# A change to a kernel

A Trainium2 kernel in raw Bass. Each change is traced through the code before it is run; then its result is given, and at the end why.

## The inputs

From the reference program:

~~~python
kernel_name = 'mk_sandwich_d1_jaxref_r4_2db92d'
_drawn_inputs = setup_inputs
def setup_inputs(seed: int=0):
    np.random.seed(seed)
    _w = jnp.asarray
    def _L0_attn_setup():
        import jax, jax.numpy as jnp
        import numpy as np
        DIM = 256
        EPS = 1e-05
        def _layernorm(x, w, b):
            mu = jnp.mean(x, axis=-1, keepdims=True)
            var = jnp.mean(jnp.square(x - mu), axis=-1, keepdims=True)
            return (x - mu) * jax.lax.rsqrt(var + EPS) * w + b
        key = jax.random.key(seed)
        ks = jax.random.split(key, 7)
        C = DIM
        x = jax.random.normal(ks[0], (4, 1024, C), dtype=jnp.float32)
        norm_w = jnp.ones((C,), dtype=jnp.float32)
        norm_b = jnp.zeros((C,), dtype=jnp.float32)
        s = 1.0 / np.sqrt(C)
        qkv_w = jax.random.uniform(ks[1], (3 * C, C), dtype=jnp.float32, minval=-s, maxval=s)
        qkv_b = jax.random.uniform(ks[2], (3 * C,), dtype=jnp.float32, minval=-s, maxval=s)
        proj_w = jax.random.uniform(ks[3], (C, C), dtype=jnp.float32, minval=-s, maxval=s)
        proj_b = jax.random.uniform(ks[4], (C,), dtype=jnp.float32, minval=-s, maxval=s)
        return {'x': x, 'norm_w': norm_w, 'norm_b': norm_b, 'qkv_w': qkv_w, 'qkv_b': qkv_b, 'proj_w': proj_w, 'proj_b': proj_b}
    _L0_attn_in = _L0_attn_setup()
    def _L0_ffn_setup():
        import jax, jax.numpy as jnp
        import numpy as np
        B, M, D = (4, 512, 256)
        N, P = (64, 32)
        key = jax.random.key(seed)
        k1, k2, k3, k4 = jax.random.split(key, 4)
        x = jax.random.normal(k1, (B, M, D), dtype=jnp.float32)
        phi = jax.random.normal(k2, (D, N, P), dtype=jnp.float32) * (1.0 / np.sqrt(D))
        W = jax.random.normal(k3, (N, D, D), dtype=jnp.float32) * (1.0 / np.sqrt(D))
        b = jax.random.normal(k4, (N, D), dtype=jnp.float32) * 0.01
        return {'x': x, 'phi': phi, 'W': W, 'b': b}
    _L0_ffn_in = _L0_ffn_setup()
    _d = {'L0_attn_x': _L0_attn_in['x'], 'L0_attn_norm_w': _L0_attn_in['norm_w'], 'L0_attn_norm_b': _L0_attn_in['norm_b'], 'L0_attn_qkv_w': _L0_attn_in['qkv_w'], 'L0_attn_qkv_b': _L0_attn_in['qkv_b'], 'L0_attn_proj_w': _L0_attn_in['proj_w'], 'L0_attn_proj_b': _L0_attn_in['proj_b'], 'L0_ffn_phi': _L0_ffn_in['phi'], 'L0_ffn_W': _L0_ffn_in['W'], 'L0_ffn_b': _L0_ffn_in['b']}
    _x0 = _d['L0_attn_x']
    _d['L0_attn_x'] = jax.random.normal(jax.random.fold_in(jax.random.key(seed), 1), (2, 2048, 256), dtype=_x0.dtype)
    del _x0
    return _d
def setup_inputs(seed=0):
    import zlib
    import numpy as np
    out = dict(_drawn_inputs(seed))
    spreads = {'L0_attn_norm_w': (1.0, 0.2), 'L0_attn_norm_b': (0.0, 0.1)}
    factors = {'L0_attn_proj_b': 8.0, 'L0_ffn_b': 8.0}
    for name, (base, spread) in spreads.items():
        noise = np.random.default_rng([zlib.crc32(name.encode()), seed]).standard_normal(out[name].shape)
        drawn = base * np.exp(spread * noise) if base else spread * noise
        out[name] = jnp.asarray(drawn.astype(out[name].dtype))
    for name, factor in factors.items():
        out[name] = (out[name] * factor).astype(out[name].dtype)
    return out
~~~

## The kernel

This version passes the check below. Parts that the changes do not touch are left out, as marked.

~~~python
import math
from contextlib import ExitStack
import concourse.bass as bass
from concourse import mybir
F32 = mybir.dt.float32
F16 = mybir.dt.float16
I32 = mybir.dt.int32
ALU = mybir.AluOpType
ACT = mybir.ActivationFunctionType
AX_X = mybir.AxisListType.X
AX_XY = mybir.AxisListType.XY
P = 128
# ... lines 13 to 31 left out
class Count:
    def __init__(self, eng, sem):
        self.eng, self.sem, self.base, self.n = eng, sem, 0, 0
    def add(self, ins):
        ins.then_inc(self.sem, 1)
        self.n += 1
        return ins
    def wait(self):
        self.eng.wait_ge(self.sem, self.base + self.n)
    def wait_apart(self):
        wait_apart(self.eng, self.sem, self.base + self.n)
    def enter(self, i, per):
        self.outer = (self.base, self.n, per)
        self.base, self.n = self.base + self.n + i * per, 0
    def leave(self, turns):
        base, n, per = self.outer
        assert self.n == per, (self.n, per)
        self.base, self.n = base + n + turns * per, 0
def build(nc, x, norm_w, norm_b, qkv_w, qkv_b, proj_wT, proj_b, phi, ffn_w, ffn_bT, out):
    B, T, C = x.shape
    N, D, _ = ffn_w.shape
    NP = phi.shape[1] * phi.shape[2]
    Q = phi.shape[2]
    NJ = T // P
# ... lines 56 to 58 left out
    NT = NP // P
# ... lines 60 to 72 left out
    with ExitStack() as ctx:
# ... lines 74 to 86 left out
        r_y = sb("r_y", [P, B * NT * C])
# ... lines 88 to 101 left out
        yf = r_y[:, :].rearrange("p (b t c) -> p b t c", b=B, t=NT)
        yl0 = r_y[:, :].bitcast(F16).rearrange("p (b t h c) -> p b t h c", b=B, t=NT, h=2)[:, :, :, 0, :]
        yh0 = r_1[:, 4096:6160].bitcast(F16).rearrange("p (b t c) -> p b t c", b=B, t=NT // 2)
        yhl1 = r_xn[:, 4096:8208].bitcast(F16).rearrange("p (t b c) -> p b t c", b=B, t=NT // 2)
        def yh(b, t):
            return yh0[:, b, t, 0:C + 1] if t < NT // 2 else yhl1[:, b, t - NT // 2, 0:C + 1]
        def yl(b, t):
            return yl0[:, b, t] if t < NT // 2 else yhl1[:, b, t - NT // 2, YC:YC + C]
# ... lines 110 to 143 left out
        eT1 = r_xn[:, 2048:4096].bitcast(F16).rearrange("p (h t m) -> p h t m", h=2, t=NT)
# ... lines 145 to 149 left out
        eT0 = a.take(2048, F16).rearrange("p (h t m) -> p h t m", h=2, t=NT)
# ... lines 151 to 170 left out
        wmx, wtop, bmx = sm.take(NT // 2 + 1), sm.take(1), sm.take(1)
# ... lines 172 to 176 left out
        ymx = sm.take(NT)
# ... lines 178 to 183 left out
        mvC = sm.take(4).rearrange("p (w s) -> p w s", w=2)
        tl = sm.take(16).rearrange("p (w s) -> p w s", w=2)
        te = sm.take(6).rearrange("p (w s) -> p w s", w=2)
# ... lines 187 to 189 left out
        psM = ctx.enter_context(nc.psum_tensor("psM", [P, 2048], F32))
        bk = [psM[:, i * 512:(i + 1) * 512] for i in range(4)]
# ... lines 192 to 197 left out
        dve_own, pool_own = sem("dve_own"), sem("pool_own")
# ... lines 199 to 232 left out
        stats_read = sem("stats_read")
        last_ready = sem("last_ready")
        l_done, m1_ready, m0_ready = sem("l_done"), sem("m1_ready"), sem("m0_ready")
# ... lines 236 to 241 left out
        eh_ready, el_ready = [sem(f"eh_ready{b}") for b in range(B)], [sem(f"el_ready{b}") for b in range(B)]
# ... lines 243 to 245 left out
        eps_ready, var_ready, fin_ready = sem("eps_ready"), sem("var_ready"), sem("fin_ready")
# ... lines 247 to 259 left out
        H_BANKS = [bk[0], bk[1], psL_[0], psL_[1], psL_[2], psL_[3], bk[2], bk[3], bk[0], bk[1], psL_[0], psL_[1], psL_[2], bk[2], bk[2], bk[2]]
        H_AFTER = [0, 0, 0, 0, 0, 0, 0, 0, 2, 4, 6, 8, 10, 14, 28, 30]
        base = E1[:, 0:512].rearrange("p (w c) -> p w c", w=2)
        last_fo = E1[:, 512:1024].rearrange("p (w c) -> p w c", w=2)
        last_u = E1[:, 1024:1536].rearrange("p (w c) -> p w c", w=2)
        FOLD = [bk[w][:, 288:288 + EP * GJ] for w in range(2)]
        X1_AT = {0: 0, 2: 1, 4: 2, 6: 3, 8: 4, 10: 5, 11: 6, 12: 7}
        X1_AFTER = [0, 1, 0, 3, 2, 5, 6, 4]
        X1_BANK = [bk[3 - j // 4 % 2].bitcast(F16) for j in X1_AT]
        block = ctx.enter_context(nc.Block())
        @block.sync
        def _(sp):
# ... lines 272 to 298 left out
            sp.dma_start(Wx, w_v[NT - 1]).then_inc(W2_loaded, 16)
            for w in range(2):
                sp.dma_start(byx[:, w], b_v[NT - 2 + w]).then_inc(b23_loaded, 16)
            def load_d(j):
                sp.dma_start(dB, d_dram[bass.ds(j, 1)].rearrange("j p g m -> p (j g m)")).then_inc(dB_loaded, 16)
            def block_io(nb, last):
                for j in range(NJ):
                    store_d(nb, j)
                    if last and j == 9:
# ... lines 308 to 315 left out
                    if j % 4 == 3 and not last:
                        sp.wait_ge(W_max, (nb - 1) * TB + (q + 1))
                        sp.dma_start(Wx, w_v[bass.ds((nb - 1) * TB + (q + NT // 2 - 1), 1)].rearrange(
# ... lines 319 to 323 left out
            with sp.Fori(1, NB - 1) as nb:
# ... lines 325 to 327 left out
            sp.dma_start(Wz, w_v[NT - 1]).then_inc(W3_loaded, 16)
# ... lines 329 to 350 left out
            with sp.Fori(3, NJ) as j:
# ... lines 352 to 357 left out
            for b in (1, 0):
                sp.wait_ge(last_ready, 2 - b)
                sp.dma_start(out_v[:, b, NJ - 1, :], last_fo[:, 1 - b, :]).then_inc(out_stored[1 - b], 16)
# ... lines 361 to 363 left out
        def _(pool):
# ... lines 365 to 372 left out
            own.wait()
            nc.gpsimd.affine_select(out=ident[:, :], in_=ident[:, :], compare_op=ALU.not_equal, fill=1.0,
                                    base=0, pattern=[[-1, P]], channel_multiplier=1).then_inc(pool_const, 1)
# ... lines 376 to 378 left out
            def fold_weights():
                own.add(nc.gpsimd.memset(w_fold[:, :], 0.0))
                own.add(nc.gpsimd.memset(fmask, 0.0))
                own.wait()
                for q in range(EP):
                    own.add(nc.gpsimd.affine_select(out=w_fold[:, :].rearrange("p (q r) -> p q r", q=EP),
                                                    in_=w_fold[:, :].rearrange("p (q r) -> p q r", q=EP),
                                                    compare_op=ALU.not_equal, fill=1.0, base=-Q * q,
                                                    pattern=[[0, EP], [-1, Q]], channel_multiplier=1))
                    own.wait()
                    own.add(nc.gpsimd.memset(fmask[q * Q:(q + 1) * Q, q, :], 1.0))
                    own.wait()
# ... lines 391 to 394 left out
            def x_terms(g):
# ... lines 396 to 401 left out
                own.add(nc.gpsimd.tensor_scalar(e2, mvx[:, b, tn, 1], 1.0 + EPS, EPS * EPS, ALU.mult, ALU.add))
                own.wait()
                own.add(rsqrt(r1[:, b, tn], e2))
                own.add(nc.gpsimd.tensor_scalar(nm, mvx[:, b, tn, 0], -1.0, 0.0, ALU.mult, ALU.add))
                own.wait()
                nc.gpsimd.tensor_tensor(n1[:, b, tn], nm, r1[:, b, tn], ALU.mult).then_inc(n1_ready, 1)
            def residual_terms(b):
# ... lines 409 to 411 left out
                own.add(nc.gpsimd.tensor_scalar(e1, mvx[:, b, :, 1], EPS, 1.0, ALU.add, ALU.mult))
                own.add(nc.gpsimd.tensor_scalar(nm, mvx[:, b, :, 0], -1.0, 0.0, ALU.mult, ALU.add))
                own.wait()
                own.add(rsqrt(r0[:, b], e1))
                own.wait()
                nc.gpsimd.tensor_tensor(n0[:, b], nm, r0[:, b], ALU.mult).then_inc(r0_ready, 1)
# ... lines 418 to 422 left out
            nc.gpsimd.tensor_scalar(ident16, ident, 1.0, 0.0, ALU.mult, ALU.add).then_inc(ident16_ready, 1)
            fold_weights()
            def y_terms(b, p):
# ... lines 426 to 431 left out
                own.add(nc.gpsimd.tensor_scalar(e, ssq[:, b, t2], 1.0 / C, EPS, ALU.mult, ALU.add))
                own.wait()
                rsqrt(ry[:, b, t2], e).then_inc(ry_ready, 1)
            def x3_terms(b, p):
# ... lines 436 to 442 left out
                own.add(nc.gpsimd.tensor_scalar(e, mv2[:, b, t2, 1], EPS, X_SCALE ** -2, ALU.add, ALU.mult))
                own.add(nc.gpsimd.tensor_scalar(nm, mv2[:, b, t2, 0], -1.0, 0.0, ALU.mult, ALU.add))
                own.wait()
                own.add(rsqrt(r3[:, b, t2], e))
                own.wait()
                nc.gpsimd.tensor_tensor(n3[:, b, t2], nm, r3[:, b, t2], ALU.mult).then_inc(r3_ready, 1)
            def x3_lo(b, p):
                t2 = slice(2 * p, 2 * p + 2)
                pool.wait_ge(x3h_ready, X_AT[b, p] + 1)
                nc.gpsimd.tensor_tensor(x3n[:, b, t2, 1, :], xy[:, b, t2, :], x3n[:, b, t2, 0, :],
                                        ALU.subtract).then_inc(x3l_ready, 1)
# ... lines 454 to 462 left out
            own.add(nc.gpsimd.tensor_tensor(ny.rearrange("p (b j) -> p b j", b=B), n0, ry, ALU.mult))
# ... lines 464 to 467 left out
            def lo_second(j):
                pool.wait_ge(eh_ready[0], 2 * j + 2)
                nc.gpsimd.tensor_tensor(eT0[:, 1, 8:16, :].rearrange("p t m -> p (t m)"), ET0[:, 1024:2048],
                                        eT0[:, 0, 8:16, :].rearrange("p t m -> p (t m)"), ALU.subtract).then_inc(el_pool, 1)
            def mean(b, seq):
                t = tl[:, 1 - b, :]
                wait_apart(pool, u_copied, seq + 1)
                nc.gpsimd.tensor_scalar(t[:, 2:3], t[:, 0:1], -1.0 / C, 0.0, ALU.mult, ALU.add).then_inc(mean_ready, 1)
            def finish(b, j, seq, n):
                w = 1 - b
                t = tl[:, w, :]
                wait_apart(pool, usq_ready, seq + 3)
                own.add(nc.gpsimd.tensor_scalar(t[:, 4:5], t[:, 3:4], 1.0 / C, t[:, 1:2], ALU.mult, ALU.add))
                own.wait()
                own.add(rsqrt(t[:, 5:6], t[:, 4:5]))
                own.wait()
                own.add(nc.gpsimd.tensor_tensor(t[:, 6:7], t[:, 5:6], t[:, 2:3], ALU.mult))
                own.wait()
                own.add(nc.gpsimd.tensor_tensor(t[:, 7:8], ny[:, bass.ds(j + b * NJ, 1)], t[:, 6:7], ALU.add))
                own.wait_apart()
                own.add(nc.gpsimd.tensor_scalar(fz[:, w, :], u[:, w, :], t[:, 5:6], t[:, 7:8], ALU.mult, ALU.add))
                own.wait()
                wait_apart(pool, out_stored[w], 16 * n + 16)
                nc.gpsimd.tensor_tensor(fo[:, w, :], fz[:, w, :],
                                        xres[:, b, bass.ds(j, 1), :].rearrange("p j c -> p (j c)"),
                                        ALU.add).then_inc(fin_ready, 1)
            def last_rsqrt(b):
                w = 1 - b
                pool.wait_ge(eps_ready, w + 1)
                pool.wait_ge(var_ready, w + 1)
# ... lines 498 to 503 stand in the diff
                finish(1, j, 2 * j, j)
                mean(0, 2 * j + 1)
            with pool.Fori(0, NJ - 2) as j:
                own.enter(j, 10)
                comb_pool(j)
# ... lines 509 to 515 stand in the diff
        @block.scalar
        def _(act):
            act.dma_start(pb_rows[Q - 1:Q], proj_b.rearrange("(o c) -> o c", o=1)).then_inc(rows_loaded, 16)
            act.dma_start(bT[:, :, :], ffn_bT.rearrange("(k p) n -> p k n", p=P)).then_inc(rows_loaded, 16)
            act.sem_inc(d_copied, 2)
            act.sem_inc(ysum_ready, 2)
            def copy(o, i, scale=1.0):
                return nc.scalar.activation(o, i, ACT.Copy, scale=scale)
            def bias_rows():
                act.wait_ge(brow_done, 1)
                copy(b_rows, bk[1][0:N, 0:C]).then_inc(brow_ready, 1)
                act.wait_ge(brow_ready, 1)
                act.dma_start(b_dram, b_rows.unsqueeze(1).broadcast_to([N, Q, C])).then_inc(b_stored, 16)
            def xhat(t):
                b, j = t // NJ, t % NJ
                act.wait_ge(n1_ready, GROUP_OF[b, j] + 1)
                if t >= 4:
                    act.wait_ge(xh_used, t - 3)
                nc.scalar.activation(xbuf[:, t % 4, 0:C - 1], xres[:, b, j, 0:C - 1], ACT.Identity,
                                     bias=n1[:, b, j:j + 1], scale=r1[:, b, j:j + 1]).then_inc(xh_ready, 1)
            def xT_copy(p):
                b, j = 2 * p // NJ, 2 * p % NJ
                act.wait_ge(xh_used, 2 * p + 2)
                copy(xx[:, 1 - b, j:j + 2], bk[2 + p % 2][:, :].rearrange("p (j c) -> p j c", j=2)).then_inc(xT_evac, 1)
            def weights_copy():
                act.wait_ge(wprod_done, 1)
                copy(G, bk[0][:, :].rearrange("p (k c) -> p k c", k=K)).then_inc(wprod_evac, 1)
                act.wait_ge(wprod_done, 2)
                copy(U, bk[1][:, :].rearrange("p (k c) -> p k c", k=K)).then_inc(wprod_evac, 1)
            def S_copy(b):
# ... lines 546 to 580 left out
            def xd_hi(p):
                act.wait_ge(xd_turned, p + 1)
                copy(xxT[:, 1, 2 * p:2 * p + 2, 0].rearrange("p j k t -> p j (k t)"),
                     bk[3][:, :].rearrange("p (j c) -> p j c", j=2)).then_inc(xdh_ready, 1)
# ... lines 585 to 587 left out
            def tanh(nb, j):
                act.wait_ge(d_done, nb * NJ + (j + 1))
                act.wait_ge(s_split, nb * NJ + (j + 1))
                nc.scalar.activation(tF[:, j % 2, :], bk[j % 2][:, :], ACT.Tanh, scale=khalf).then_inc(t_ready, 1)
            def d_copy(nb, j):
                act.wait_ge(d_stored[j % 2], nb * (32 * NJ) + (64 * (j // 2) + 16))
                copy(dS[:, j % 2, :], bk[j % 2][:, :]).then_inc(d_copied, 1)
            def token_sums_copy():
                act.wait_ge(xs_done, 1)
                for b in range(B):
                    copy(xsum[:, b], bk[2 + b][:, :]).then_inc(xs_copied, 1)
            def half_sums_copy():
                act.wait_ge(xhalf_done, 1)
                copy(xhalf, bk[2][:, 0:K * B]).then_inc(xhalf_ready, 1)
# ... lines 602 to 651 left out
            def block_act(nb, last):
                for j in range(NJ):
                    tanh(nb, j)
                    d_copy(nb, j)
                    if j % 4 == 2 and not last:
# ... lines 657 to 659 left out
                    if last and j - 2 in X1_AT:
                        x1_copy(X1_AT[j - 2])
                    if last and j in (5, 7, 9, 11):
                        y_hi((j - 5) // 2)
                if last:
                    y_hi(4)
                    y_hi(5)
            with act.Fori(1, NB - 1) as nb:
# ... lines 668 to 680 left out
            def expo(b, j, g):
                c = slice(512 * g, 512 * g + 512)
                src = logits_at(j) if b else E0
                w = 1 - b
                if b:
                    act.wait_ge(l_added, 4 * j + g + 1)
                nc.scalar.activation(E[b][:, c], src[:, c], ACT.Exp, bias=ebias[:, w, g:g + 1],
                                     scale=kap[:, 0:1]).then_inc(E_ready[b], 1)
            def exps(b, j, first):
                if b and not first:
                    act.wait_ge(ET_ready[1], 2 * j)
                act.wait_ge(m1_ready if b else m0_ready, j + 1)
                for g in range(GJ):
                    expo(b, j, g)
            def his(b, j):
                if b:
                    act.wait_ge(comb_done, 2 * j - 1)
                else:
                    act.wait_ge(comb_done, 2 * j)
                hi(b, j, 0)
                hi(b, j, 1)
            def eps_square(b, z, done):
                nc.scalar.activation(tl[:, 1 - b, 1:2], z, ACT.Square, scale=epsc).then_inc(done, 1)
            def u_copy(b, seq):
                w = 1 - b
                act.wait_ge(comb_done, seq + 1)
                act.wait_ge(fin_ready, seq + 1)
                nc.scalar.activation(u[:, w, :], bk[3 - b][:, 0:C], ACT.Copy, accum_out=tl[:, w, 0:1])
                eps_square(b, bk[3 - b][:, C:C + 1], u_copied)
            def u_square(b, seq):
                w = 1 - b
                act.wait_ge(mean_ready, seq + 1)
# ... lines 713 to 718 stand in the diff
                exps(0, j, False)
                his(1, j)
                u_square(1, 2 * j - 2)
                u_copy(0, 2 * j - 1)
                his(0, j)
                u_square(0, 2 * j - 1)
            slots_out_act(1)
            slots_out_act(3)
            exps(1, 0, True)
            act.wait_ge(m0_ready, 1)
            for g in range(GJ):
                expo(0, 0, g)
            y_hi(6)
            hi(1, 0, 0)
            hi(1, 0, 1)
            y_hi(7)
# ... lines 735 to 742 stand in the diff
        @block.vector
        def _(dve):
            own = Count(dve, dve_own)
            V = nc.vector
            dve.sem_inc(s_split, 2)
            dve.sem_inc(slots_evac, 4)
            dve.sem_inc(usq_ready, 2)
            dve.sem_inc(y_out, 2)
            for i in range(2):
                dve.sem_inc(d_stored[i], 16)
                dve.sem_inc(out_stored[i], 16)
            V.memset(xbuf[:, :, C - 1:C], 1.0).then_inc(ones_ready, 1)
            def stats(g):
                b, j, n = X_GROUPS[g]
                dve.wait_ge(x_loaded[g], 16)
                if g >= 2:
                    dve.wait_ge(stats_x, g - 1)
                for i in range(n):
                    own.add(V.bn_stats(stat[:, g % 2, i, :], xres[:, b, j + i, :]))
                own.wait()
                for i in range(n):
                    ins = V.bn_aggr(mvx[:, b, j + i, :], stat[:, g % 2, i, :])
                ins.then_inc(stats_x, 1)
            def bias_columns():
                for s in range(KS):
                    own.add(V.tensor_tensor_reduce(junk[:, s, :], w_raw[:, s, :], bbc, 1.0, 0.0, ALU.mult, ALU.add,
                                                   bcol[:, s:s + 1]))
            def weight_scale():
                dve.wait_ge(par_loaded, 16 * N_PAR)
                own.add(V.tensor_tensor(w_aug, w_raw, wbc.unsqueeze(1).broadcast_to([P, KS, C]), ALU.mult))
            def centre_projection():
                own.add(V.tensor_reduce(wm, wpT, AX_X, ALU.add))
                own.wait()
                own.add(V.tensor_scalar(wm, wm, 1.0 / C, None, ALU.mult))
                own.wait()
                V.tensor_tensor(wpT, wpT, wm.unsqueeze(2).broadcast_to([P, K, C]), ALU.subtract).then_inc(wprime_ready, 1)
            def proj_bias():
# ... lines 780 to 782 left out
                own.wait()
                own.add(V.tensor_scalar(pbm[P - Q:P, 1:2], pbm[P - Q:P, 0:1], 1.0 / C, None, ALU.mult))
                own.wait()
                own.add(V.tensor_scalar(pb_rows, pb_rows, pbm[P - Q:P, 1:2], None, ALU.subtract))
# ... lines 787 to 789 left out
            def primed_weights():
                own.wait()
                own.add(V.tensor_tensor(w_aug[:, :, 0:C - 1], w_aug[:, :, 0:C - 1],
                                        w_aug[:, :, C - 1:C].broadcast_to([P, KS, C - 1]), ALU.subtract))
                own.wait()
# ... lines 795 to 810 left out
            def pow2_scale(i, top, least, done):
                c = slice(i, i + 1)
                own.add(V.tensor_scalar(gm[:, c], top, least, None, ALU.max))
                own.wait()
                own.add(V.tensor_scalar(gm[:, c].bitcast(I32), gm[:, c].bitcast(I32), 0x7F800000, None, ALU.bitwise_and))
                own.wait()
                own.add(V.tensor_scalar(isg[:, c], gm[:, c], 2.0 ** -TOP_EXP, None, ALU.mult))
                own.wait()
# ... lines 819 to 824 left out
            V.tensor_reduce(gm[0:1, 0:1], bk[0][0:1, 0:P], AX_X, ALU.max).then_inc(phi_top, 1)
            dve.wait_ge(phi_spread, 1)
            pow2_scale(0, bk[0][:, C:C + 1], 2.0 ** -100, phi_scale)
            dve.wait_ge(phi_scale, 1)
            own.add(V.tensor_scalar(kap[:, 0:1], isg[:, 0:1], 1.0 / X_SCALE, None, ALU.mult))
            own.add(V.tensor_scalar(kap[:, 1:2], isg[:, 0:1], -1.0 / X_SCALE, None, ALU.mult))
            own.add(V.tensor_scalar(khalf, isg[:, 0:1], 0.5 / X_SCALE, None, ALU.mult))
# ... lines 832 to 834 left out
            for k in range(K):
                for src, c in phi_quadrants(k):
                    own.add(V.tensor_scalar(phs[:, 0, k, c].rearrange("p (t c) -> p t c", c=Q), src, sg[:, 0:1], None, ALU.mult))
            own.wait()
            for k in range(K):
                for src, c in phi_quadrants(k):
                    ins = V.scalar_tensor_tensor(phs[:, 1, k, c].rearrange("p (t c) -> p t c", c=Q), src, sg[:, 0:1],
                                                 phs[:, 0, k, c].rearrange("p (t c) -> p t c", c=Q), ALU.mult, ALU.subtract)
            ins.then_inc(phi_split, 1)
            def add_x(b, p):
# ... lines 845 to 849 left out
                for t in range(2):
                    V.scalar_tensor_tensor(xy[:, b, 2 * p + t, :], xres[:, b, 2 * p + t, :], r0[:, b, 2 * p + t:2 * p + t + 1],
                                           bank[:, t], ALU.mult, ALU.add).then_inc(y_added, 1)
            def split(nb, j):
                dve.wait_ge(t_ready, nb * NJ + (j + 1))
                dve.wait_ge(slots_used, nb * NJ + (j + 1))
                own.add(V.tensor_scalar(thl[:, j % 2, 0], tF[:, j % 2], S_SCALE, None, ALU.mult))
                own.wait()
                V.scalar_tensor_tensor(thl[:, j % 2, 1], tF[:, j % 2], S_SCALE, thl[:, j % 2, 0],
                                       ALU.mult, ALU.subtract).then_inc(s_split, 1)
            def residual(b, p):
                dve.wait_ge(ry_ready, Y_AT[b, p] + 1)
                for t in (2 * p, 2 * p + 1):
                    own.add(V.scalar_tensor_tensor(xres[:, b, t, :], xy[:, b, t, :], ry[:, b, t:t + 1],
                                                   xres[:, b, t, :], ALU.mult, ALU.add))
            def stats_x2(b, p):
                i = X_AT[b, p]
                own.wait()
# ... lines 868 to 871 left out
                own.wait()
# ... lines 873 to 875 left out
            def xd_diff(p):
# ... lines 877 to 880 left out
                V.tensor_tensor(xd[:, o2], xy[:, 0, t2, :], xy[:, 1, t2, :], ALU.subtract).then_inc(xd_ready, 1)
            def xd_lo(p):
                dve.wait_ge(xdh_ready, p + 1)
                V.tensor_tensor(xxT[:, 1, 2 * p:2 * p + 2, 1].rearrange("p j k t -> p j (k t)"),
                                bk[3][:, :].rearrange("p (j c) -> p j c", j=2),
                                xxT[:, 1, 2 * p:2 * p + 2, 0].rearrange("p j k t -> p j (k t)"),
                                ALU.subtract).then_inc(xdl_ready, 1)
# ... lines 888 to 901 left out
            def block_dve(nb, last):
                for j in range(1, NJ):
                    split(nb, j)
                    if j % 4 == 2:
                        y_bias((nb - 1) * TB + j // 4, j // 4, bk[2 + j // 4 % 2], by[:, j // 4 % 2],
                               b_loaded[j // 4 % 2], (nb - 1) * (8 * TB) + (16 * (j // 8) + 16))
                    if j % 4 == 1 and not last:
                        weight_max((nb - 1) * TB + j // 4)
                    if last and j == 1:
                        weight_max((NB - 2) * TB)
                        top_of()
                    if last and j == 4:
                        top_scale(bk[3][:, 0:EP])
                    if last and j in (6, 8, 10, 12):
                        y_lo((j - 6) // 2)
                if not last:
# ... lines 918 to 923 left out
            def top_of():
                dve.wait_ge(ysum_ready, 2 + NT // 2)
                own.add(V.tensor_reduce(pm[:, 1:2], ymx[:, 0:NT // 2], AX_X, ALU.max))
                dve.wait_ge(W_max, NT // 2 + 1)
                own.add(V.tensor_reduce(wtop, wmx, AX_X, ALU.max))
                own.wait()
                own.add(V.tensor_tensor(pm[:, 1:2], pm[:, 1:2], bmx, ALU.max))
                own.wait()
                own.add(V.scalar_tensor_tensor(pm[:, 1:2], wtop, float(T * C), pm[:, 1:2], ALU.mult, ALU.max))
                own.wait()
                own.add(V.transpose(topT, pm[:, 1:2].broadcast_to([P, Q])))
                own.wait()
                own.add(V.tensor_reduce(top4[:, EP:EP + 1], topT, AX_X, ALU.max))
                own.wait()
                V.tensor_scalar(top4[:, 0:EP], fmask[:, :, 0], top4[:, EP:EP + 1], None, ALU.mult).then_inc(top_masked, 1)
            def top_scale(folded):
                dve.wait_ge(top_folded, 1)
                own.add(V.tensor_reduce(top4[:, EP:EP + 1], folded, AX_X, ALU.max))
                own.wait()
                pow2_scale(1, top4[:, EP:EP + 1], 2.0 ** -100, scale_ready)
                dve.wait_ge(scale_ready, 1)
                V.tensor_scalar(epsc, sg[:, 1:2], math.sqrt(EPS), 2.0 ** 37, ALU.mult, ALU.min).then_inc(all_scales, 1)
            def slots_out(nb, halves, first=False):
                dve.wait_ge(slots_used, nb * NJ + (NJ + 2))
                if first:
                    dve.wait_ge(xhalf_ready, 1)
                for i in halves:
                    k, b = i // 2, i % 2
                    V.tensor_scalar(slT[:, k, :, b, :],
                                    psL[:, i * 512:(i + 1) * 512].rearrange("p (n q) -> p n q", q=Q),
                                    (0.5 - b) / (X_SCALE * S_SCALE), xhalf[:, i:i + 1],
                                    ALU.mult, ALU.add).then_inc(slots_evac, 1)
# ... lines 956 to 966 left out
            def y_lo(i):
# ... lines 968 to 970 left out
                if h < 2:
                    V.scalar_tensor_tensor(yl0[:, b, t4], yf[:, b, t4, :], sg[:, 1:2], yh0[:, b, t4, 0:C],
                                           ALU.mult, ALU.subtract).then_inc(yl_ready, 1)
                else:
                    u4 = slice(4 * h - 8, 4 * h - 4)
                    V.scalar_tensor_tensor(yhl1[:, b, u4, YC:YC + C], yf[:, b, t4, :], sg[:, 1:2], yhl1[:, b, u4, 0:C],
                                           ALU.mult, ALU.subtract).then_inc(yl_ready, 1)
            split(1, 0)
            slots_out(0, range(2 * K), True)
            with dve.Fori(1, NB - 1) as nb:
                own.enter(nb - 1, NJ)
                block_dve(nb, False)
                own.leave(NB - 2)
            block_dve(NB - 1, True)
            def lo(b, j, half):
                dve.wait_ge(eh_ready[b], 2 * j + 1 + half)
                V.tensor_tensor(eT[b][:, 1, 8 * half:8 * half + 8, :].rearrange("p t m -> p (t m)"),
                                ET[b][:, 1024 * half:1024 * half + 1024],
                                eT[b][:, 0, 8 * half:8 * half + 8, :].rearrange("p t m -> p (t m)"),
                                ALU.subtract).then_inc(el_ready[b], 1)
            def turn(b, j, half):
                dve.wait_ge(E_ready[b], 4 * j + 2 * half + 2)
                g2 = slice(2 * half, 2 * half + 2)
                V.transpose(ET[b].rearrange("p (t g r) -> p g t r", g=GJ, r=Q)[:, g2],
                            E[b].rearrange("p (g t c) -> p g t c", g=GJ, c=Q)[:, g2]).then_inc(ET_ready[b], 1)
            def turns(b, j):
                dve.wait_ge(eh_ready[b], 2 * j)
                if b:
                    dve.wait_ge(el_ready[1], 2 * j)
                else:
                    dve.wait_ge(el_ready[0], j)
                    dve.wait_ge(el_pool, j)
            def l_max(j, g):
                dve.wait_ge(l_done, 4 * j + g + 1)
                own.add(V.tensor_reduce(lmax[:, 0, g:g + 1], logits_at(j)[:, 512 * g:512 * g + 512], AX_X, ALU.max))
            def mask(w, done):
                V.tensor_tensor(fmax[:, w], lmax[:, w].unsqueeze(1).broadcast_to([P, EP, GJ]), fmask,
                                ALU.mult).then_inc(done, 1)
            def mask1():
                own.wait()
                mask(0, m1_masked)
            def mask0(j):
                dve.wait_ge(l_added, 4 * j + 4)
                mask(1, m0_masked)
            def add_max(j, g):
                c = slice(512 * g, 512 * g + 512)
                V.tensor_tensor_reduce(E0[:, c], logits_at(j)[:, c], dB[:, c], 1.0, -3.0e38, ALU.add, ALU.max,
                                       lmax[:, 1, g:g + 1]).then_inc(l_added, 1)
            def exp_bias(w, j, bank, folded, done):
                dve.wait_ge(folded, j + 1)
# ... lines 1021 to 1031 stand in the diff
                add_max(j, 0)
                add_max(j, 1)
                exp_bias(0, j, FOLD[1], m1_folded, m1_ready)
                if first:
                    y_lo(7)
                add_max(j, 2)
                add_max(j, 3)
                mask0(j)
                lo(0, j - 1, 0)
                turns(1, j)
                turn(1, j, 0)
                exp_bias(1, j, FOLD[0], m0_folded, m0_ready)
# ... lines 1044 to 1052 stand in the diff
            l_max(0, 2)
            y_lo(5)
            slots_out(NB - 1, (0, 2))
            l_max(0, 3)
            mask1()
            dve.wait_ge(dB_loaded, 16)
            for g in range(GJ):
                add_max(0, g)
            mask0(0)
            exp_bias(0, 0, psL_[3][:, 0:EP * GJ], m1_folded, m1_ready)
            y_bias3(0)
            y_bias3(1)
            for i in range(2):
                dve.wait_ge(d_stored[i], 64 * (NB * NJ // 2) + 16)
            turn(1, 0, 0)
            y_bias3(2)
            exp_bias(1, 0, FOLD[0], m0_folded, m0_ready)
            y_bias3(3)
            turn(1, 0, 1)
            dve.wait_ge(yp_done, NB * TB)
# ... lines 1073 to 1094 stand in the diff
                V.bn_stats(stat[:, 0, w, :], bk[3 - b][:, 0:C]).then_inc(stats_read, 1)
                dve.wait_ge(stats_read, 1 + w)
                V.bn_aggr(mvC[:, w, :], stat[:, 0, w, :]).then_inc(var_ready, 1)
            dve.wait_ge(ET_ready[1], 2 * NJ)
            last_base(1)
            last_base(0)
            lo(0, NJ - 1, 1)
            last_tail(1)
            last_out(1)
            last_tail(0)
            last_out(0)
        @block.tensor
        def _(pe):
            mm = nc.tensor.matmul
            pe.sem_inc(slots_used, 2)
            pe.wait_ge(pool_const, 1)
            def bias_rows():
                pe.wait_ge(rows_loaded, 32)
                for k in range(K):
                    ins = mm(bk[1][0:N, k * P:(k + 1) * P], bT[:, k, :], ident[:, :], start=True, stop=True)
                ins.then_inc(brow_done, 1)
            def weight_products():
                pe.wait_ge(wprime_ready, 1)
                wq, wk, wv = w_aug[:, 0:K], w_aug[:, K:2 * K], w_aug[:, 2 * K:3 * K]
                for i in range(K):
                    for k in range(K):
                        ins = mm(bk[0][:, i * C:(i + 1) * C], wk[:, k, i * P:(i + 1) * P], wq[:, k, :], start=(k == 0), stop=(k == K - 1))
                ins.then_inc(wprod_done, 1)
                for i in range(K):
                    for k in range(K):
# ... lines 1125 to 1127 left out
                        ins = mm(bk[1][:, i * C:(i + 1) * C], wv[:, k, i * P:(i + 1) * P], wpT[:, k, :], start=(k == 0), stop=(k == K - 1))
                ins.then_inc(wprod_done, 1)
            def s_tile(t):
# ... lines 1131 to 1139 left out
                for k in range(K):
                    o = t % 2 * C + k * P
                    ins = nc.tensor.transpose(bk[2 + p % 2][:, o:o + P], xbuf[:, t % 4, k * P:(k + 1) * P], ident[:, :])
                ins.then_inc(xh_used, 1)
            def phi_turn():
                pe.wait_ge(phi_max, 1)
                pe.wait_ge(wprod_evac, 1)
                nc.tensor.transpose(bk[0][0:1, 0:P], pm[:, 0:1], ident[:, :]).then_inc(phi_row, 1)
            def phi_broadcast():
                pe.wait_ge(phi_top, 1)
                mm(bk[0][:, C:C + 1], one_row, gm[0:1, 0:1], start=True, stop=True).then_inc(phi_spread, 1)
# ... lines 1151 to 1183 left out
            for i in range(WARM):
                mm(bk[0][:, 0:P], ident[:, :], ident[:, :], start=True, stop=True)
# ... lines 1186 to 1201 left out
            def turn_xd(p):
# ... lines 1203 to 1207 left out
                for t in range(2):
                    for k in range(K):
                        o = t * C + k * P
                        ins = nc.tensor.transpose(bk[3][:, o:o + P], xd[:, 2 * (p % 2) + t, k * P:(k + 1) * P], ident[:, :])
# ... lines 1212 to 1215 left out
            def d_tile(nb, j):
                pe.wait_ge(d_copied, nb * NJ + (j + 1))
                for k in range(K):
                    for hx, hp in ((0, 0), (0, 1), (1, 0)):
                        ins = mm(bk[j % 2][:, :].rearrange("p (q m) -> p q m", q=EP), xxT[:, 1, j, hx, k, :],
# ... lines 1221 to 1234 left out
            def y_product(yb_, q, last):
                if last and q:
                    pe.wait_ge(x1_copied, (0, 2, 4, 7)[q])
                if last and q == 1:
# ... lines 1239 to 1243 left out
                for b in range(B):
                    for k in range(K):
                        for n in range(EP):
                            ins = mm(bk[2 + q % 2][n * Q:(n + 1) * Q, b * C:(b + 1) * C], slT[:, k, n * TB + q, b, :],
# ... lines 1248 to 1261 left out
            def token_sums():
# ... lines 1263 to 1265 left out
                for b in range(B):
                    for r in range(NJ // GJ):
                        for g in range(GJ):
                            ins = mm(bk[2 + b][g * Q:(g + 1) * Q, :], ones16[:, :],
                                     x3n[:, b, r * GJ + g].rearrange("p h c -> p (h c)"), start=(r == 0), stop=(r == NJ // GJ - 1))
                ins.then_inc(xs_done, 1)
            def half_sums():
                pe.wait_ge(xs_copied, B)
                for k in range(K):
                    for b in range(B):
                        for h in range(2):
                            ins = mm(bk[2][:, k * B + b:k * B + b + 1], xsum[:, b, h * C + k * P:h * C + (k + 1) * P], half_mean,
# ... lines 1278 to 1306 left out
            def slots_ahead(nb, j, last):
# ... lines 1308 to 1310 left out
                elif not last:
                    d_tile(nb + 1, j + 2 - NJ)
            def block_pe(nb, last):
                for j in range(NJ):
                    slots_ahead(nb, j, last)
                    if last and j in X1_AT:
                        turn_x1(X1_AT[j], j // 4)
                    if last and j == 3:
                        pe.wait_ge(x1_copied, 2)
                        top_fold(bk[3][:, 0:EP])
                    if j % 4 == 1:
                        y_product(nb - 1, j // 4, last)
                    if last and j == NJ - 3:
                        first_logits(0)
                    if last and j == NJ - 2:
# ... lines 1326 to 1342 left out
            with pe.Fori(1, NB - 1) as nb:
                block_pe(nb, False)
            block_pe(NB - 1, True)
            def high(b, t, acc, first):
                mm(acc, eT[b][:, 0, t, :], yh(b, t), start=first, stop=False)
                mm(acc[:, 0:C], eT[b][:, 0, t, :], yl(b, t), start=False, stop=False)
            def low(b, t, acc, last):
                return mm(acc, eT[b][:, 1, t, :], yh(b, t), start=False, stop=last)
            def lows_ready(b, j, half, last):
                if b:
                    pe.wait_ge(el_ready[1], 2 * j + half + 1)
                elif half and last:
                    pe.wait_ge(el_ready[0], NJ + 1)
                else:
                    pe.wait_ge(el_pool if half else el_ready[0], j + 1)
            def combine(b, j, seq, more, first=False):
                acc = bk[3 - b][:, 0:C + 1]
                if first:
                    pe.wait_ge(E1_ready, 4)
                    pe.wait_ge(m0_masked, 1)
                    pe.wait_ge(zcol_ready, 3)
                else:
                    pe.wait_ge(u_copied, seq - 1)
                pe.wait_ge(eh_ready[b], 2 * j + 1)
                for t in range(NT):
                    if first and t in (0, 8, 12):
                        pe.wait_ge(yl_ready, {0: 4, 8: 6, 12: 8 - b}[t])
                    if t == 8:
                        if more and not b and not first:
                            fold(1, j + 1, FOLD[0], m0_masked, m0_folded)
                        pe.wait_ge(eh_ready[b], 2 * j + 2)
# ... lines 1374 to 1383 stand in the diff
                pe.wait_ge(m0_masked, j)
                pe.wait_ge(x1_loaded, 16 * j - 16)
                for g in range(GJ):
                    logits(j, g, x1_now.rearrange("p (h k t) -> p h k t", h=2, k=K))
            def y_product3(q):
                if q == 0:
                    pe.wait_ge(slots_evac, NB * 4 + 2)
                    pe.wait_ge(slots_evac_act, 2)
                if q == TB - 1:
                    pe.wait_ge(m1_ready, 1)
                if q < 2:
                    W, loaded, value = Wt[:, q], W_loaded[q], (NB - 1) * (8 * TB) + 16
                else:
                    W, loaded, value = ((Wx, W2_loaded, 16), (Wz, W3_loaded, 16))[q - 2]
                pe.wait_ge(loaded, value)
                t = (NB - 1) * TB + q
                for b in range(B):
                    for k in range(K):
                        for n in range(EP):
                            ins = mm(psL_[q][n * Q:(n + 1) * Q, b * C:(b + 1) * C], slT[:, k, n * TB + q, b, :],
                                     W[:, n, k, :], start=(k == 0), stop=(k == K - 1))
                ins.then_inc(yp_done, 1)
            first_logits(3)
            y_product3(0)
            fold(0, 0, psL_[3][:, 0:EP * GJ], m1_masked, m1_folded)
            y_product3(1)
            y_product3(2)
            pe.wait_ge(E1_ready, 1)
            fold(1, 0, FOLD[0], m0_masked, m0_folded)
            y_product3(3)
# ... lines 1414 to 1418 left out
            with pe.Fori(1, NJ - 1) as j:
# ... lines 1420 to 1450 left out
~~~

## The check

Each version is built for the chip and then run in the instruction-level simulator with its race detector on. The run must end, and the outputs must be finite and agree with the reference within bounds. A version can fail by a data race, a semaphore race, a deadlock, NaN or inf, wrong values, a read of memory that it has not written, or a refusal by the build. The simulator fills memory that was never written with NaN and refuses most reads of bytes that still belong to an earlier tile.

## Change 1, to the kernel above

~~~diff
--- before.py
+++ after.py
@@ -498,6 +498,7 @@
                 own.add(nc.gpsimd.tensor_tensor(te[:, w, 1:2], te[:, w, 0:1], mvC[:, w, 1:2], ALU.add))
                 own.wait()
                 rsqrt(te[:, w, 2:3], te[:, w, 1:2]).then_inc(rstd_ready, 1)
+            pool.wait_ge(el_ready[1], 2)
             lo_second(0)
             def comb_pool(j):
                 mean(1, 2 * j)
@@ -509,7 +510,9 @@
                 lo_second(j + 1)
                 finish(0, j, 2 * j + 1, j)
                 own.leave(NJ - 2)
-            comb_pool(NJ - 2)
+            mean(1, 2 * NJ - 4)
+            mean(0, 2 * NJ - 3)
+            finish(1, NJ - 2, 2 * NJ - 4, NJ - 2)
             last_rsqrt(1)
             finish(0, NJ - 2, 2 * NJ - 3, NJ - 2)
             last_rsqrt(0)
@@ -713,6 +716,19 @@
                 act.wait_ge(usq_ready, seq + 1)
                 nc.scalar.activation(ujunk[:, w, :], u[:, w, :], ACT.Square, bias=tl[:, w, 2:3],
                                      accum_out=tl[:, w, 3:4]).then_inc(usq_ready, 1)
+            def last_act(j):
+                exps(1, j, False)
+                u_copy(1, 2 * j - 2)
+                act.wait_ge(m0_ready, j + 1)
+                expo(0, j, 0)
+                expo(0, j, 1)
+                his(1, j)
+                expo(0, j, 2)
+                expo(0, j, 3)
+                u_square(1, 2 * j - 2)
+                u_copy(0, 2 * j - 1)
+                his(0, j)
+                u_square(0, 2 * j - 1)
             def comb_act(j):
                 exps(1, j, False)
                 u_copy(1, 2 * j - 2)
@@ -735,8 +751,9 @@
             hi(0, 0, 0)
             hi(0, 0, 1)
             act.wait_ge(all_scales, 1)
-            with act.Fori(1, NJ) as j:
+            with act.Fori(1, NJ - 1) as j:
                 comb_act(j)
+            last_act(NJ - 1)
             for b in (1, 0):
                 act.wait_ge(stats_read, 2 - b)
                 nc.scalar.activation(te[:, 1 - b, 0:1], bk[3 - b][:, C:C + 1], ACT.Square, scale=epsc).then_inc(eps_ready, 1)
@@ -1021,11 +1038,12 @@
                 own.add(V.tensor_reduce(m1[:, w], bank.rearrange("p (q g) -> p g q", q=EP), AX_X, ALU.max))
                 own.wait()
                 V.tensor_scalar(ebias[:, w], m1[:, w], kap[:, 1:2], E_LOG, ALU.mult, ALU.add).then_inc(done, 1)
-            def comb_dve(j, first=False):
+            def comb_dve(j, first=False, last=False):
                 for g in range(GJ):
                     l_max(j, g)
                 mask1()
                 if first:
+                    lo(1, 0, 0)
                     lo(1, 0, 1)
                 dve.wait_ge(ET_ready[0], 2 * j)
                 wait_apart(dve, dB_loaded, 16 * j + 16)
@@ -1044,9 +1062,12 @@
                 turn(1, j, 1)
                 turns(0, j)
                 turn(0, j, 0)
-                turn(0, j, 1)
+                if not last:
+                    turn(0, j, 1)
                 lo(1, j, 0)
                 lo(1, j, 1)
+                if last:
+                    turn(0, j, 1)
             l_max(0, 0)
             l_max(0, 1)
             y_lo(4)
@@ -1073,22 +1094,25 @@
             turn(0, 0, 0)
             turn(0, 0, 1)
             y_lo(6)
-            lo(1, 0, 0)
-            comb_dve(1, True)
-            with dve.Fori(2, NJ) as j:
+            comb_dve(1, first=True)
+            with dve.Fori(2, NJ - 1) as j:
                 own.enter(j - 2, 6)
                 comb_dve(j)
-                own.leave(NJ - 2)
+                own.leave(NJ - 3)
+            comb_dve(NJ - 1, last=True)
             lo(0, NJ - 1, 0)
             def last_base(b):
                 w = 1 - b
                 own.add(V.tensor_scalar(base[:, w, :], xres[:, b, NJ - 1, :], ny[:, NJ - 1 + b * NJ:NJ + b * NJ], None, ALU.add))
             def last_out(b):
                 w = 1 - b
+                dve.wait_ge(var_ready, 1 + w)
+                dve.wait_ge(eps_ready, 1 + w)
+                own.add(V.tensor_scalar(last_u[:, w, :], bk[3 - b][:, 0:C], mvC[:, w, 0:1], None, ALU.subtract))
+                own.wait()
                 dve.wait_ge(rstd_ready, 1 + w)
-                own.add(V.tensor_scalar(last_u[:, w, :], bk[3 - b][:, 0:C], mvC[:, w, 0:1], te[:, w, 2:3], ALU.subtract, ALU.mult))
-                own.wait()
-                V.tensor_tensor(last_fo[:, w, :], last_u[:, w, :], base[:, w, :], ALU.add).then_inc(last_ready, 1)
+                V.scalar_tensor_tensor(last_fo[:, w, :], last_u[:, w, :], te[:, w, 2:3], base[:, w, :],
+                                       ALU.mult, ALU.add).then_inc(last_ready, 1)
             def last_tail(b):
                 w = 1 - b
                 dve.wait_ge(comb_done, 2 * NJ - b)
@@ -1374,10 +1398,13 @@
                     high(b, t, acc, t == 0)
                 if more and (b or first):
                     fold(1 - b, j + 1, FOLD[b], (m0_masked, m1_masked)[b], (m0_folded, m1_folded)[b])
-                for t in range(NT):
+                order = list(range(NT))
+                if first and not b:
+                    order = order[8:] + order[:8]
+                for t in order:
                     if t % 8 == 0:
                         lows_ready(b, j, t // 8, not more)
-                    ins = low(b, t, acc, t == NT - 1)
+                    ins = low(b, t, acc, t == order[-1])
                 ins.then_inc(comb_done, 1)
             def next_logits(j):
                 pe.wait_ge(E1_ready, 4 * j)
~~~

### Trace

1. The hunks in order.
- Pool: `pool.wait_ge(el_ready[1], 2)` before `lo_second(0)`.
- Pool tail: `comb_pool(NJ - 2)` unrolled as `mean(1)`, `mean(0)`, `finish(1)`; touches `tl`, `mean_ready`, `usq_ready`, `fin_ready`.
- ACT: new `last_act`, with `expo(0, j, 2..3)` after `his(1, j)`; touches `E0`, `E_ready[0]`, `eh_ready[1]`.
- ACT loop ends at NJ-1, then `last_act(NJ - 1)`.
- DVE: `lo(1, 0, 0)` moves into `comb_dve(first)`, behind `l_max` and `mask1`.
- DVE: with `last`, `turn(0, j, 1)` follows the two `lo(1, j, ·)`.
- DVE loop shortened, `own.leave(NJ - 3)`; `last_out` rewritten; touches `bk[3 - b]`, `mvC`, `te`, `last_u`, `base`, `last_fo`, `var_ready`, `eps_ready`, `rstd_ready`.
- PE: low pass order 8..15, 0..7 for `first and not b`; `stop` on `order[-1]`.

2. Numbers. T = 2048, so NJ = 16. NP = 64·32 = 2048, so NT = 16. The waits `4 * j + g + 1` give GJ = 4.

3. Does `el_ready[1] >= 2` close a cycle? It needs `lo(1,0,0)` and `lo(1,0,1)`, both in `comb_dve(1)` after `l_max(1, g)` and `mask1`.
- `l_max(1, g)` waits for `l_done` 5..8, from PE's `logits(1, kb, ...)` calls. Those wait for `y_out`, which DVE raises in `y_bias3`, ahead of `comb_dve(1)`.
- In the passing code `lo(1,0,1)` already follows `l_max(1, ·)`, and `combine(1, 0)` waits `el_ready[1] >= 2` for its second half. PE must therefore issue the j = 1 logits before any j = 0 low pass of batch 1.
- `el_pool >= 1` is consumed by `lows_ready(0, 0, 1)` on PE and by `turns(0, 1)` on DVE, which comes after the `lo` pair.
- The PE call order (1414-1450) is left out. The constants `comb_done, 2 * NJ - b` and `seq` put batch 1 ahead of batch 0, so PE has passed `el_ready[1] >= 2` before it asks for `el_pool`.
No cycle forms. Only DVE increments `el_ready[1]`.

4. Moved `lo(1, 0, 0)`. It waits `eh_ready[1] >= 1`. The overwrite of `ET[1]` is `turn(1, 1, 0)`, behind `turns(1, 1)` with `el_ready[1] >= 2`. PE's first-half lows wait `el_ready[1] >= 1`. The one added dependence is on `mask1`, which needs only `l_done`. Its `own` adds are unchanged.

5. PE order for `combine(0, 0, first)`. At t = 8, `lows_ready(0,0,1,False)` waits `el_pool >= 1`. At t = 0 it waits `el_ready[0] >= 1`, from `lo(0, 0, 0)` in `comb_dve(1)`. Both waits still precede their halves. `start` sits only on `high(b, 0)`, and `order[-1]` = 7 takes `stop` and the `comb_done` increment. The Trainium skill (TensorE: Matmul & The Clock Gate) states that matmuls start and end in program order, so that increment covers all 16.

6. Pool tail, j = 14. The old order was `mean(1,28)`, `finish(1,14,28)`, `mean(0,29)`; now `mean(0,29)` comes before `finish(1)`.
- `mean(0,29)` waits `u_copied >= 30`, from `u_copy(0, 29)` in `last_act(15)`.
- That copy waits `comb_done >= 30` and `fin_ready >= 30`.
- If `fin_ready` started at 0, `u_copy(1, 0)` would need `finish(1, 0)`, which needs that same copy through `mean` and `u_square`. The passing code would hang, so a seed exists; its line is left out (365-372).
- The `u[:, w]` reuse fixes the seed's meaning. `u_copy(seq)` overwrites what `finish(seq - 2)` read, and finishes 0..seq-2 number seq-1, so seq+1 implies a seed of 2. This matches `dve.sem_inc(usq_ready, 2)`.
- With 2, value 30 needs finishes 0..27. `finish(0, 13, 27, 13)` ends the loop, ahead of `mean(0,29)`.
- With 1 it would need `finish(28)` and hang, but the printed seeds of this two-slot scheme (`usq_ready`, `d_copied`, `s_split`, `y_out`) are 2.
The evidence points to no deadlock here.

7. Data in the Pool tail. `mean(0,29)` writes `tl[:,1,2:3]`. Its earlier readers are `u_square(0,27)`, covered by `finish(27)` waiting `usq_ready >= 30`, and the multiply in `finish(27)`, covered by `own.wait()`. `finish(1,14)` uses only w = 0 columns, so it does not meet `mean(0)`. `mean_ready` still counts 29 then 30 in sequence order. `u_square(1,28)` waits for 29 and `finish(28)` waits `usq_ready >= 31`. The two `mean` calls add nothing to `own`.

8. `last_act(15)` against the last DVE trip.
- `his(1,15)` needs `comb_done >= 29` and, through `hi` (body left out), the transposes of batch 1.
- On DVE, `turn(1,15,0)`, `exp_bias(1)` and `turn(1,15,1)` need `E_ready[1]` = 62 and 64 and `m0_folded`, none from `E_ready[0]`.
- `turn(0,15,0)` waits `E_ready[0] >= 62`, met by `expo` 0 and 1.
- `lo(1,15,0/1)` wait `eh_ready[1]` = 31 and 32, from `his(1)`.
- `turn(0,15,1)` waits for 64, from `expo` 2 and 3, which follow `his(1)` with no further wait.
The chain is acyclic.

9. Guards of the split `expo`. The call `exps(0, j, False)` carried only `m0_ready >= j + 1`, and `last_act` keeps it. `E0[:, c]` is written by `add_max`. `mask0` waits `l_added >= 64`, and the fold and `exp_bias` lead on to `m0_ready` = 16. The delayed `turn(0,15,1)` remains behind `turns(0,15)`. `ET_ready[0]` still goes 31 then 32 in half order, which `hi(0,15,·)` consumes.

10. DVE counts. `Fori(2, 15)` runs j = 2..14, 13 trips, equal to NJ-3. Each trip has 4 `l_max` and 2 `exp_bias` adds, which is 6. The peeled trip adds to the base after `leave`. ACT runs j = 1..14 and then 15.

11. `last_out`, PSUM bank `bk[3 - b]`.
- The new read no longer sits behind `rstd_ready`. Could it meet ACT's `Square` of `bk[3 - b][:, C:C + 1]`? The Trainium skill (PSUM — Partial Sum Buffer) states that two engines reading one bank collide even on different columns.
- `dve.wait_ge(eps_ready, 1 + w)` closes this: ACT increments in order b = 1, 0, giving 1 and 2.
- PE's writes are covered by `last_tail`'s `comb_done, 2 * NJ - b`.
- `mvC[:, w, 0:1]` is written by `bn_aggr` on the same engine, and `var_ready >= 1 + w` covers it.

12. `last_out`, remaining operands.
- `last_u` is written, then `own.wait()`, then read; that wait also covers both `last_base` adds.
- `te[:, w, 2:3]` is read after `rstd_ready`.
- `last_u`, `base` and `last_fo` are the same `E1` regions as before. The line `dve.wait_ge(ET_ready[1], 2 * NJ)` shows that the transposes out of `E1` are done.
- The `scalar_tensor_tensor` has two SBUF tensors and an SBUF pointer scalar, all from partition 0. The `tensor_scalar` takes one PSUM input.
- The value (u − mean)·rstd + base is unchanged.
- `rstd_ready` = 1 needs `finish(1,14)` and `last_rsqrt(1)`, whose inputs come from ACT and `last_tail(1)`, ahead of `last_out(1)`.

13. Weighing. No fault appears in the printed lines. The least certain point is the `fin_ready` seed in step 6, where a value below 2 would hang. The riskiest new access is the early PSUM read in `last_out`, closed by `dve.wait_ge(eps_ready, 1 + w)`. The forecast is a pass.

Verdict before the run: it passes the check (chance of passing: 80 in 100).

### Result

The version passed the check. It also gave the right result on a Trainium2 chip.

## Why change 1 passed

A near version failed with a data race:

~~~text
PsumBankConflict: PSUM bank conflict (core 0): DVE READ(psM) and the earlier Activation READ(psM) both use PSUM bank 6, partitions 0-31, and nothing orders them: the earlier instruction is Activation instruction #593 and engine DVE is only synchronized with Activation instructions through #591.
Prior Instruction I-2241 : ACT Activation wait:S[stats_read]>=1 out=[dt.float32@small_set+656:[[700, 128], [1, 1]]] in=[dt.float32@psM_set+1280:[[2048, 128], [1, 1]], 0, dt.float32@small_set+508:[[700, 128], [1, 1]], 0] func=ActivationFunctionType.Square  update:S[eps_ready]++1
[cut]
~~~

From that version to this one:

~~~diff
--- before.py
+++ after.py
@@ -1108,4 +1108,5 @@
                 w = 1 - b
                 dve.wait_ge(var_ready, 1 + w)
+                dve.wait_ge(eps_ready, 1 + w)
                 own.add(V.tensor_scalar(last_u[:, w, :], bk[3 - b][:, 0:C], mvC[:, w, 0:1], None, ALU.subtract))
                 own.wait()
~~~

The weakest place was the rewritten `last_out`. Before the change, its read of `bk[3 - b][:, 0:C]` stood behind `dve.wait_ge(rstd_ready, 1 + w)`. Pool's `last_rsqrt` raises that semaphore only after `pool.wait_ge(eps_ready, w + 1)`, so ACT's `Square` of `bk[3 - b][:, C:C + 1]` was already complete. The change moves the subtraction ahead of the `rstd_ready` wait, and that order is lost. `var_ready` does not replace it, because DVE's own `bn_aggr` raises it.

The Trainium skill (PSUM — Partial Sum Buffer) gives the rule: two engines on one bank and quadrant collide, reads against reads and disjoint columns included. `dve.wait_ge(eps_ready, 1 + w)` satisfies it, since the `Square` increments `eps_ready` on completion, 1 for b = 1 and 2 for b = 0.

The near version lacks only that line. Its message names I-2241, a `Square` that waits `stats_read>=1` and updates `eps_ready`. It reads `psM` at offset 1280 = 2·512 + 256, column C of `bk[2]`, so b = 1. The message is cut before it prints the DVE read, but the code fixes it: `bn_stats` precedes the `Square` through `stats_read`, so the only DVE read of `bk[2]` left is the `tensor_scalar` in `last_out(1)`, directly behind the added line. DVE was synchronized only through Activation #591, short of #593. The skill page reports an error and wrong reads for such overlap on trn2; the near version on a chip is not run.

The trace in hindsight. Step 11 decided it: it named the early read of `bk[3 - b]`, the bank rule and the closing `dve.wait_ge(eps_ready, 1 + w)`, which is the one line the near version lacks. Step 6 inferred the `fin_ready` seed of 2 from left-out lines; the run ended, which settles that `mean(0, 2 * NJ - 3)` ahead of `finish(1, NJ - 2, ...)` does not hang. Step 3 rested on the left-out PE call order and step 8 on the left-out body of `hi`; the finished run settles both cycle doubts. Step 11 did not spell out that `rstd_ready` had carried the order through Pool's `eps_ready` wait.

To carry over. When a PSUM read is moved ahead of a wait, list what that wait ordered through other engines, and check that every other engine's access to the same bank, reads of other columns included, is still covered by a completion semaphore.
